# A change to a kernel

A Trainium2 kernel in raw Bass. Each change is traced through the code before it is run; then its result is given, and at the end why.

## The inputs

From the reference program:

~~~python
kernel_name = 'mk_gnn_ffn_d4_gnn_r32_3b1894'
~~~

The reference program's inputs, by name, type and shape:

~~~text
x: float32 [256, 768]
src: int32 [8192]
dst: int32 [8192]
edge_type_34: int32 [8192]
L0_gnn_W1: float32 [768, 6144]
L0_gnn_a_src1: float32 [8, 768]
L0_gnn_a_dst1: float32 [8, 768]
L0_gnn_b1: float32 [6144]
L0_gnn_W2: float32 [6144, 768]
L0_gnn_a_src2: float32 [1, 768]
L0_gnn_a_dst2: float32 [1, 768]
L0_gnn_b2: float32 [768]
L0_ffn_fc1_w: float32 [96, 768]
L0_ffn_fc1_b: float32 [96]
L0_ffn_fc2_w: float32 [768, 96]
L0_ffn_fc2_b: float32 [768]
L0_ffn_gate_pair: float32 [6, 2, 768]
L0_ffn_atom_in_w: float32 [5, 96, 768]
L0_ffn_atom_in_b: float32 [5, 96]
L0_ffn_atom_out_w: float32 [5, 768, 96]
L0_ffn_atom_out_b: float32 [5, 768]
L0_ffn_balance_bias: float32 [6, 2]
L1_gnn_W1: float32 [768, 6144]
L1_gnn_a_src1: float32 [8, 768]
L1_gnn_a_dst1: float32 [8, 768]
L1_gnn_b1: float32 [6144]
L1_gnn_W2: float32 [6144, 768]
L1_gnn_a_src2: float32 [1, 768]
L1_gnn_a_dst2: float32 [1, 768]
L1_gnn_b2: float32 [768]
L1_ffn_W1: float32 [512, 768]
L1_ffn_b1: float32 [512]
L1_ffn_W2: float32 [768, 512]
L1_ffn_b2: float32 [768]
L1_ffn_Wo: float32 [768, 768]
L1_ffn_bo: float32 [768]
L1_ffn_gamma: float32 [768]
L1_ffn_beta: float32 [768]
L2_gnn_W: float32 [768, 768]
L2_gnn_b: float32 [768]
L2_ffn_router_w: float32 [768, 8]
L2_ffn_router_b: float32 [8]
L2_ffn_w1: float32 [8, 768, 64]
L2_ffn_w2: float32 [8, 768, 64]
L2_ffn_w3: float32 [8, 64, 768]
L3_gnn_W_rel: float32 [34, 768, 768]
L3_gnn_W_root: float32 [768, 768]
L3_gnn_b_rgcn: float32 [768]
L3_gnn_W_gcn: float32 [768, 768]
L3_gnn_b_gcn: float32 [768]
L3_ffn_Wr: float32 [768, 8]
L3_ffn_br: float32 [8]
L3_ffn_W1: float32 [8, 768, 96]
L3_ffn_b1: float32 [8, 96]
L3_ffn_W2: float32 [8, 96, 768]
L3_ffn_b2: float32 [8, 768]
L3_ffn_ln_g: float32 [768]
L3_ffn_ln_b: float32 [768]
~~~

## The kernel

This version passes the check below. Parts that the changes do not touch are left out, as marked.

~~~python
from contextlib import ExitStack, contextmanager
import numpy as np
import concourse.bass as bass
from concourse import mybir
FP32 = mybir.dt.float32
BF16 = mybir.dt.bfloat16
FP32R = mybir.dt.float32r
INT32 = mybir.dt.int32
UINT32 = mybir.dt.uint32
ALU = mybir.AluOpType
ACT = mybir.ActivationFunctionType
AX = mybir.AxisListType
P = 128
N = 256
M = N // P
D = 768
K = D // P
E = 8192
ET = E // P
G = 4
RING = 3
HEADS = 8
REL = 34
HALF = D // 2
NONE = -1.0e30
LN_EPS = 1e-5
DUMP = REL * N * N
ROWS = REL * N + 2 * N
DUPLICATE = 256.0
EXACT = 4096.0
NCLS, ATOMS, FH = 6, 5, 96
INNER = 512
# ... lines 33 to 35 left out
    def __init__(self, eng, sem):
        self.eng, self.sem, self.base, self.n = eng, sem, 0, 0
    def __call__(self, ins):
        ins.then_inc(self.sem, 1)
        self.n += 1
        self.eng.wait_ge(self.sem, self.base + self.n)
    @contextmanager
    def loop(self, first, last, each):
        before = self.n
        with self.eng.Fori(first, last) as i:
            self.base, self.n = (i - first) * each + before, 0
            yield i
            assert self.n == each, self.n
        self.base, self.n = 0, before + (last - first) * each
def gnn_ffn_kernel(nc, t):
    ctx = ExitStack()
    with ctx:
        def sb(name, shape, dt=FP32):
            return ctx.enter_context(nc.sbuf_tensor(name, shape, dt))
        def sem(name):
            return ctx.enter_context(nc.semaphore(name))
# ... lines 57 to 82 left out
        tril = sb("tril", [P, P])
        zero = sb("zero", [P, 512], BF16)
        zrow = sb("zrow", [P, N])
        iota = sb("iota", [P, N], BF16)
# ... lines 87 to 145 left out
        def batches(buf, n):
            return buf[:, 0:RING * G * n // 2].bitcast(BF16).rearrange("p (a g n) -> p a g n", a=RING, g=G)
        all_src, all_dst = batches(spare, N + REL), batches(a_bc[:, :, :].rearrange("p a n -> p (a n)"), N)
        hrow = prob[0:FH + 1, 0, :]
        bank = [ctx.enter_context(nc.psum_tensor(f"bank{i}", [P, 512], FP32)) for i in range(8)]
        table = nc.dram_tensor("table", (ROWS, N), FP32, kind="Internal").ap()
        cells = table.rearrange("r (n o) -> (r n) o", o=1)
        key_rows = nc.dram_tensor("key_rows", (ET // G, G * P), FP32, kind="Internal").ap()
# ... lines 154 to 163 left out
        dve_step, pool_step, act_step = sem("dve_step"), sem("pool_step"), sem("act_step")
# ... lines 165 to 182 left out
        atoms_kept, atoms_t = sem("atoms_kept"), sem("atoms_t")
        g_mm, g_kept, g_high, g_low, g_out = [sem("gcn_" + s) for s in ("mm", "kept", "high", "low", "out")]
        rw_high, rw_low = sem("rw_high"), sem("rw_low")
        r_count, r_mm, r_high, r_low, r_out, r_acc = [sem("rel_" + s) for s in ("count", "mm", "high", "low", "out", "acc")]
        x_many, x_type, x_rows, x_ready = [sem(s) for s in ("x_many", "x_type", "x_rows", "x_ready")]
        w_gathered, ld_excess = [sem("w_gathered_0"), sem("w_gathered_1")], sem("ld_excess")
# ... lines 189 to 191 left out
        def nth(c):
            return c - 1 if c < C_GAT[1] else c - 3
        NTH_GAT = (0, 18)
        SHAPES = {C_FFN0: (P, (3, 3), (ATOMS + 1) * FH), C_FFN0 + 1: (FH + 1, (3, 3), D), C_FFN1: (P, (3, 3), INNER),
                  C_FFN1 + 1: (P, (3, 1), D), C_FFN2: (P, (3, 3), INNER), C_FFN2 + 1: (P, (3, 3), INNER),
                  C_FFN2 + 2: (P, (3, 1), D), C_FFN3 + 1: (HID3 + 1, (3, 3), D), C_FFN3 + 2: (HID3 + 1, (1, 1), D)}
        WHOLE = (P, (3, 3), D)
        def used(c):
            return c + 3
        NCONST = 8
        LD_MID = {1: 16 * 3, 2: 16 * 6, 3: 16 * 11}
        def row_tiles(dram, n):
            return dram.rearrange("(k p) n -> p k n", p=n)
        def flat(ap):
            return ap.rearrange("p a b -> p (a b)")
        NODE_BANKS = [[(3, 0, 512, 0), (5, 0, 256, 512)], [(6, 0, 512, 0), (7, 0, 256, 512)]]
        SUM_BANKS = [[(0, 0, 512, 0), (2, 0, 256, 512)], [(1, 0, 512, 0), (2, 256, 512, 512)]]
        TURNED = [(1, 2, 3), (2, 5, 4), (0, 1, 2), (2, 5, 4), (0, 1, 2), (0, 1, 2), (3, 4, 5), (4, 6, 7), (0, 1, 2)]
        SUMMED = [(0, SUM_BANKS[0][1]), (1, SUM_BANKS[1][1]), (0, SUM_BANKS[0][0]), (1, SUM_BANKS[1][0])]
        HT3 = [[flat(ap[0:HID3 + 1, 2 * j:2 * j + 2, :]) for ap in (hid_hi, hid_lo)] for j in range(3)] + \
              [[ap[0:HID3 + 1, 0, 0:512] for ap in (h_hi, h_lo)]]
        ZT = [flat(ap[0:FH + 1, 2:6, :])[:, 0:ATOMS * P] for ap in (hid_hi, hid_lo)]
        REL_C = [aT_hi, aT_lo]
        REL_BANKS = [[(0, 0, 512, 0), (2, 0, 256, 512)], [(1, 0, 512, 0), (6, 0, 256, 512)]]
        REL_T = [(hid_hi, hid_lo), (xT_hi, xT_lo)]
# ... lines 217 to 232 left out
            def load_chunk(c, dram):
                load(nth(c), dram, SHAPES.get(c, WHOLE))
            def load_key(b):
                sp.wait_ge(b_same, b)
                sp.dma_start(flat(key_row[:, :, :]), key_rows[bass.ds(b, 1), :].rearrange("a n -> (a n)").partition_broadcast(P)).then_inc(ld_key, 16)
            def gat(layer):
                w1, w2, n0 = t[f"L{layer}_gnn_W1"], t[f"L{layer}_gnn_W2"], NTH_GAT[layer]
                load(n0 + 1, w1[:, 0:D])
                if layer == 0:
                    sp.wait_ge(zeroed, 1)
                    sp.dma_start(table.rearrange("(p t) n -> p t n", p=P),
                                 zrow[:, :].unsqueeze(1).to_broadcast([P, ROWS // P, N])).then_inc(cleared, 16)
                with sp.Fori(0, HEADS - 1) as h:
                    load(h * 2 + (n0 + 2), w1[:, bass.ds((h + 1) * D, D)])
                    load(h * 2 + (n0 + 3), w2[bass.ds(h * D, D), :])
                    load_key(h + (HEADS * layer + 1))
                load(n0 + 2 * HEADS, w2[(HEADS - 1) * D:HEADS * D, :])
# ... lines 250 to 270 left out
                sp.dma_start(t["out"][m * P:(m + 1) * P, :], x_sb[:, m, :]).then_inc(stored, 16)
            sp.wait_ge(stored, 16 * M)
        @block.gpsimd
        def _(pool):
            step = Steps(pool, pool_step)
            pool.memset(zrow[:, :], 0.0).then_inc(zeroed, 1)
            pool.memset(ones[:, :], 1.0).then_inc(consts, 1)
            pool.memset(zero[:, :], 0.0).then_inc(consts, 1)
            pool.memset(hat[:, :], 1.0).then_inc(w_used, 2)
            pool.memset(first[:, :], 0.0).then_inc(b_taken, 1)
            for p in range(2):
                pool.memset(small[:, p:p + 1], 0.0).then_inc(w_high[p], 1)
                pool.memset(small[:, 2 + p:3 + p], 0.0).then_inc(w_low[p], 1)
            step(pool.memset(ident[:, :], 0.0))
            step(pool.memset(tril[:, :], DUPLICATE + 1.0))
            pool.affine_select(out=ident[:, :], in_=ident[:, :], compare_op=ALU.not_equal, fill=1.0, base=0,
                               pattern=[[-1, P]], channel_multiplier=1).then_inc(consts, 1)
            pool.affine_select(out=tril[:, :], in_=tril[:, :], compare_op=ALU.is_gt, fill=1.0, base=0,
                               pattern=[[-1, P]], channel_multiplier=1).then_inc(consts, 1)
            pool.iota(iota[:, :], pattern=[[1, N]], base=0, channel_multiplier=0,
                      allow_small_or_imprecise_dtypes=True).then_inc(consts, 1)
            pool.iota(pcol[:, :], pattern=[[0, 1]], base=DUMP, channel_multiplier=1,
                      allow_small_or_imprecise_dtypes=True).then_inc(consts, 1)
            pool.iota(widx[:, :], pattern=[[P, K]], base=0, channel_multiplier=1,
                      allow_small_or_imprecise_dtypes=True).then_inc(consts, 1)
            pool.iota(iota8[:, :], pattern=[[1, 8]], base=-8, channel_multiplier=0,
                      allow_small_or_imprecise_dtypes=True).then_inc(consts, 1)
            def index(b):
                pool.wait_ge(e_added, b * (16 * G) + 16)
                pool.wait_ge(b_first, b + 1)
                pool.tensor_tensor(value[:, :], first[:, :], ones[:, 0:G], ALU.mult)
                step(pool.tensor_tensor(row_f[:, :], spill[:, bass.ds(b * G, G)], again[:, :], ALU.mult))
                pool.sem_inc(b_taken, 1)
                step(pool.tensor_tensor(row_f[:, :], row_f[:, :], key[:, bass.ds(b * G, G)], ALU.add))
                pool.sem_inc(b_turn, 1)
                step(pool.tensor_copy(row_i[:, :], row_f[:, :]))
            def add(b, g):
                pool.wait_ge(e_added, b * (16 * G) + (16 * g + 16))
                pool.sem_inc(b_turn, 1)
                pool.indirect_dma_start(
                    out=cells, out_offset=bass.IndirectOffsetOnAxis(ap=row_i[:, g:g + 1], axis=0),
                    in_=value[:, g:g + 1], in_offset=None, compute_op=ALU.add).then_inc(e_added, 16)
            def batch(b):
                index(b)
                for g in range(G):
                    add(b, g)
            pool.wait_ge(consts, NCONST)
            step(pool.tensor_copy(dump_i[:, :], pcol[:, :]))
            pool.wait_ge(cleared, 16)
            pool.indirect_dma_start(
                out=cells, out_offset=bass.IndirectOffsetOnAxis(ap=dump_i[:, :], axis=0),
                in_=zrow[:, 0:1], in_offset=None, compute_op=ALU.add).then_inc(e_added, 16)
            with step.loop(0, ET // G, 3) as b:
                batch(b)
            pool.wait_ge(x_rows, 1)
            pool.tensor_copy(xrow_i[:, :], xrow_f[:, :]).then_inc(x_ready, 1)
            pool.wait_ge(x_ready, 1)
            n = nth(C_REL + REL)
            for p in range(2):
                pool.wait_ge(w_high[p], n)
                pool.wait_ge(w_low[p], n)
                for k in range(3):
                    pool.indirect_dma_start(
                        out=w_in[:, p, k, :], out_offset=None, in_=t["L3_gnn_W_rel"],
                        in_offset=bass.IndirectOffsetOnAxis(ap=xrow_i[:, 3 * p + k:3 * p + k + 1], axis=0)).then_inc(w_gathered[p], 16)
                if p == 0:
                    pool.wait_ge(e_added, 16 * ET + 16)
                    pool.wait_ge(r_count, REL - 1)
                    for m in range(M):
                        pool.indirect_dma_start(
                            out=ct[:, 0, m, :], out_offset=None, in_=table,
                            in_offset=bass.IndirectOffsetOnAxis(ap=xrow_i[:, K + m:K + m + 1], axis=0)).then_inc(ld_excess, 16)
        @block.tensor
        def _(pe):
            def mm(out, lhsT, rhs, start=True, stop=True, **kw):
                return pe.matmul(out, lhsT, rhs, start=start, stop=stop, **kw)
            def mm3(outs, lhsT, start, stop, **kw):
                for a in range(2):
                    for out, rhs in outs:
                        for b in range(2 - a):
                            last = mm(out, lhsT[a], rhs[b], start and a + b == 0, stop and a == 1, **kw)
                return last
            def part(hi, lo, *idx):
                return hi[idx], lo[idx]
            def weights(n):
                for p in range(2):
                    pe.wait_ge(w_low[p], n + 1)
            def chunk(c):
                weights(nth(c))
            def seed(banks):
                for b in banks:
                    last = mm(bank[b][:, :], zero[:, 0:P], zero[:, :], True, False, skip_group_check=True)
                return last
            def transposed(i):
                for m in range(M):
                    pe.wait_ge(ln_xn, 2 * i + m + 1)
                    for j in range(3):
                        for k in (2 * j, 2 * j + 1):
                            last = pe.transpose(bank[TURNED[i][j]][:, (k % 2) * N + m * P:(k % 2) * N + (m + 1) * P],
                                                xn[:, m, k * P:(k + 1) * P], ident[:, :])
                        if m == M - 1:
                            last.then_inc(ln_t, 1)
            def pair(mark, before, k):
                if k % 2 == 0:
                    pe.wait_ge(mark, before + k // 2 + 1)
            def nodes(m, banks, lhs, rhs, mark=None, before=0):
                n = len(lhs)
                for k in range(n):
                    if mark is not None:
                        pair(mark, before, k)
                    last = mm3([(bank[b][:, c0:c1], rhs(k, o, o + c1 - c0)) for (b, c0, c1, o) in banks[m]],
                               lhs[k], k == 0, k == n - 1)
                return last
            def add(m, lhs, rhs, end=False, mark=None, before=0):
                n = len(lhs)
                for k in range(n):
                    if mark is not None:
                        pair(mark, before, k)
                    last = mm3([(bank[b][:, c0:c1], rhs(k, o, o + c1 - c0)) for (b, c0, c1, o) in SUM_BANKS[m]],
                               lhs[k], False, end and k == n - 1, skip_group_check=True)
                return last
            def node_tile(hi, lo, m, ks):
                return [(hi[:, k, m * P:(m + 1) * P], lo[:, k, m * P:(m + 1) * P]) for k in range(ks)]
            def of_w(half, rows_=P):
                return lambda k, c0, c1: (w_hi[0:rows_, half, k, c0:c1], w_lo[0:rows_, half, k, c0:c1])
            def of_h(sm, c0, c1):
                return h_hi[:, sm, c0:c1], h_lo[:, sm, c0:c1]
            def spread(u):
                pe.wait_ge(scored, u + 1)
                for m in range(M):
                    last = mm(bank[7][:, m * P:(m + 1) * P], scal[:, m:m + 1].to_broadcast([P, P]), ident[:, :])
                last.then_inc(src_row, 1)
            def turn(u):
                pe.wait_ge(normed, u + 1)
                for sm in range(M):
                    for m in range(M):
                        last = pe.transpose(bank[7][:, sm * N + m * P:sm * N + (m + 1) * P], alpha[:, m, sm * P:(sm + 1) * P], ident[:, :])
                last.then_inc(aT_mm, 1)
            def parts_kept(u):
                pe.wait_ge(aT_low, u + 1)
                pe.wait_ge(h_low, u * 2 + 2)
            def gat(layer, between=lambda: None):
                c0, n0, b0 = C_GAT[layer], NTH_GAT[layer], layer * HEADS
                def up(h, n, first=False):
                    for m, banks in ((0, (5, 6)), (1, (3, 4))):
                        if not first:
                            pe.wait_ge(z_kept, (h + HEADS * layer) * 3 + (-2 if m == 0 else 0))
                        if m == 1 and first:
                            between()
                        for k in range(K):
                            if m == 0 and k % 3 == 0:
                                pe.wait_ge(w_low[k // 3], n + 1)
                            if m == 0 and first:
                                pair(ln_low, 6 * layer, k)
                            last = mm3([(bank[banks[j]][:, 0:HALF], part(w_hi, w_lo, slice(0, P), 0, k, slice(j * HALF, (j + 1) * HALF)))
                                        for j in range(2)],
                                       part(xT_hi, xT_lo, slice(0, P), k, slice(m * P, (m + 1) * P)), k == 0, k == K - 1)
                        last.then_inc(*((h_mm, 1) if m == 0 else (w_used, 2 if first else 1)))
                def down(h, n, i0, i1):
                    for i in range(i0, i1):
                        m, k = i // K, i % K
                        if m == 0 and k % 2 == 0:
                            pe.wait_ge(hid_low, (h + HEADS * layer) * 3 + (k // 2 + 1))
                        if m == 0 and k % 3 == 0:
                            pe.wait_ge(w_low[k // 3], n + 1)
                        last = mm3([(bank[b][:, c0_:c1], of_w(1)(k, o, o + c1 - c0_)) for (b, c0_, c1, o) in SUM_BANKS[m]],
                                   part(hid_hi, hid_lo, slice(0, P), k, slice(m * P, (m + 1) * P)), False,
                                   False, skip_group_check=True)
                    if i1 == M * K:
                        last.then_inc(w_used, 1)
                def down_last(h, n):
                    for j in range(3):
                        pe.wait_ge(hid_low, (h + HEADS * layer) * 3 + j + 1)
                    weights(n)
                    for m, (b, c0_, c1, o) in SUMMED:
                        for k in range(K):
                            last = mm3([(bank[b][:, c0_:c1], of_w(1)(k, o, o + c1 - c0_))],
                                       part(hid_hi, hid_lo, slice(0, P), k, slice(m * P, (m + 1) * P)), False,
                                       k == K - 1, skip_group_check=True)
                        if b == 1:
                            last.then_inc(w_used, 2)
                        elif (b, m) != (2, 0):
                            last.then_inc(sum_mm, 1)
                def attend(h):
                    for j, b in enumerate((5, 3, 4)):
                        for k in (2 * j, 2 * j + 1):
                            for sm in range(M):
                                last = mm3([(bank[b][:, (k % 2) * N:(k % 2 + 1) * N], part(aT_hi, aT_lo, slice(0, P), sm))],
                                           of_h(sm, k * P, (k + 1) * P), sm == 0, sm == M - 1)
                        last.then_inc(att_mm, 1)
                up(0, n0 + 1, True)
                if layer == 0:
                    pe.wait_ge(e_mask, 1)
                seed((0, 1, 2))
                spread(9 * layer)
                turn(9 * layer)
                parts_kept(9 * layer)
                attend(0)
                with pe.Fori(1, HEADS) as h:
                    up(h, h * 2 + n0)
                    down(h - 1, h * 2 + (n0 + 1), 0, 3)
                    spread(h + 9 * layer)
                    down(h - 1, h * 2 + (n0 + 1), 3, 8)
                    turn(h + 9 * layer)
                    down(h - 1, h * 2 + (n0 + 1), 8, M * K)
                    parts_kept(h + 9 * layer)
                    attend(h)
                down_last(HEADS - 1, n0 + 2 * HEADS)
                spread(HEADS + 9 * layer)
                pe.wait_ge(h_high, (HEADS + 9 * layer) * 4 + 4)
                turn(HEADS + 9 * layer)
                parts_kept(HEADS + 9 * layer)
                for m in range(M):
                    nodes(m, NODE_BANKS, [part(aT_hi, aT_lo, slice(0, P), sm, slice(m * P, (m + 1) * P)) for sm in range(M)],
                          of_h).then_inc(att2_mm, 1)
            pe.wait_ge(consts, NCONST)
            seed((0,)).then_inc(e_used, RING)
            transposed(0)
            def count():
                pe.wait_ge(key_made, 1)
                pe.transpose(bank[7][0:ET, 0:P], key[:, :], ident[:, :]).then_inc(key_turned, 1)
                seed((1,))
                def count_batch(b, a):
                    pe.wait_ge(e_hot, b + 1)
                    for g in range(G):
                        for m in range(M):
                            last = mm(bank[m][:, 0:N + REL], all_dst[:, a, g, m * P:(m + 1) * P], all_src[:, a, g, :],
                                      False, False, skip_group_check=True)
                    last.then_inc(e_used, 1)
                with pe.Fori(0, ET // G // RING) as i:
                    for a in range(RING):
                        count_batch(i * RING + a, a)
                for a in range(ET // G % RING):
                    count_batch(ET // G // RING * RING + a, a)
                for m in range(M):
                    last = mm(bank[m][:, :], zero[:, 0:P], zero[:, :], False, True, skip_group_check=True)
                last.then_inc(e_cnt, 1)
            gat(0, count)
            transposed(1)
            chunk(C_FFN0)
            for k in range(K):
                pair(ln_low, 3, k)
                last = mm3([(bank[3][0:NCLS, 0:ATOMS * FH], of_w(0)(k, FH, (ATOMS + 1) * FH))],
                           part(xT_hi, xT_lo, slice(0, P), k, slice(0, NCLS)), k == 0, k == K - 1)
            last.then_inc(f_mm[0], 1)
            for k in range(K):
                last = mm3([(bank[4][0:FH, 0:N], part(xT_hi, xT_lo, slice(0, P), k))], of_w(0)(k, 0, FH), k == 0, k == K - 1)
            last.then_inc(w_used, 1)
            pe.wait_ge(atoms_kept, 1)
            for a in range(ATOMS):
                last = pe.transpose(bank[2][0:FH, a * NCLS:(a + 1) * NCLS], atoms[:, a * FH:(a + 1) * FH], ident[0:NCLS, 0:NCLS])
            last.then_inc(atoms_t, 1)
            for sm in range(M):
                for m in range(M):
                    last = pe.transpose(bank[7][:, sm * N + m * P:sm * N + (m + 1) * P], cnt[:, 0, m, sm * P:(sm + 1) * P], ident[:, :])
            last.then_inc(e_cntT, 1)
            pe.wait_ge(f_dve[0], 3)
            mm(bank[5][0:FH + 1, 0:2 * NCLS], ones[0:NCLS, 0:FH + 1], flat(wdiag[:, :, :])).then_inc(f_mm[0], 1)
            pe.wait_ge(f_dve[0], 7)
            chunk(C_FFN0 + 1)
            hid0 = [part(hid_hi, hid_lo, slice(0, FH + 1), 0, slice(m * P, (m + 1) * P)) for m in range(M)]
            nodes(0, NODE_BANKS, [hid0[0]] + [(ZT[0][:, d * P:(d + 1) * P], ZT[1][:, d * P:(d + 1) * P]) for d in range(ATOMS)],
                  of_w(1, FH + 1)).then_inc(f_mm[0], 1)
            pe.wait_ge(e_cntT_low, 1)
            nodes(1, NODE_BANKS, [hid0[1]], of_w(1, FH + 1)).then_inc(w_used, 1)
            transposed(2)
            gat(1)
            transposed(3)
            def columns(count, half, hi, lo, ks, first_bank, marks, mark, before):
                for c in range(count):
                    for k in range(ks):
                        if c == 0:
                            pair(mark, before, k)
                        last = mm3([(bank[first_bank + c // 2][:, (c % 2) * N:(c % 2 + 1) * N], part(hi, lo, slice(0, P), k))],
                                   of_w(half)(k, c * P, (c + 1) * P), k == 0, k == ks - 1)
                    if c % 2:
                        last.then_inc(marks[c // 2], 1)
            chunk(C_FFN1)
            columns(INNER // P, 0, xT_hi, xT_lo, K, 3, (f_mm[1], w_used), ln_low, 9)
            chunk(C_FFN1 + 1)
            columns(K, 1, hid_hi, hid_lo, INNER // P, 5, (f_mm[1], f_mm[1], w_used), f_dve[1], 0)
            chunk(C_FFN1 + 2)
            nodes(0, NODE_BANKS, node_tile(xT_hi, xT_lo, 0, K), of_w(0), f_dve[1], 2).then_inc(f_mm[1], 1)
            nodes(1, NODE_BANKS, node_tile(xT_hi, xT_lo, 1, K), of_w(0)).then_inc(w_used, 1)
            def gcn(s, half, c):
                chunk(c)
                nodes(0, NODE_BANKS, node_tile(xT_hi, xT_lo, 0, K), of_w(half), ln_low, 12 + 9 * s).then_inc(g_mm, 1)
                nodes(1, NODE_BANKS, node_tile(xT_hi, xT_lo, 1, K), of_w(half)).then_inc(w_used, 1)
                pe.wait_ge(e_cntT_low, 1)
                pe.wait_ge(g_low, 2 * s + 2)
                for m in range(M):
                    nodes(m, NODE_BANKS, [part(cntT_hi, cntT_lo, slice(0, P), sm, slice(m * P, (m + 1) * P)) for sm in range(M)],
                          of_h).then_inc(g_out, 1)
            def router(s):
                pe.wait_ge(rw_low, s - 1)
                for m in range(M):
                    for k in range(K):
                        if m == 0:
                            pair(ln_low, 15 + 9 * (s - 2), k)
                        last = mm3([(bank[6][:, m * 8:(m + 1) * 8], part(rw_hi, rw_lo, slice(0, P), slice(k * 8, (k + 1) * 8)))],
                                   part(xT_hi, xT_lo, slice(0, P), k, slice(m * P, (m + 1) * P)), k == 0, k == K - 1)
                last.then_inc(f_mm[s], 1)
            transposed(4)
            gcn(0, 1, C_GCN2)
            transposed(5)
            router(2)
            for half, banks in ((0, (3, 4)), (1, (5, 7))):
                chunk(C_FFN2 + half)
                for m, b in enumerate(banks):
                    for k in range(K):
                        last = mm3([(bank[b][:, :], of_w(half)(k, 0, INNER))], part(xT_hi, xT_lo, slice(0, P), k, slice(m * P, (m + 1) * P)),
                                   k == 0, k == K - 1)
                last.then_inc(w_used, 1)
            pe.wait_ge(x_many, 1)
            mm(bank[1][:, 0:2], ones[:, :], many[:, 0:2]).then_inc(x_type, 1)
            pe.wait_ge(f_dve[2], 2)
            for j in range(2):
                for k in (2 * j, 2 * j + 1):
                    for m in range(M):
                        last = pe.transpose(bank[3 + j][:, (k % 2) * N + m * P:(k % 2) * N + (m + 1) * P],
                                            flat(neg_b[:, 2 * m:2 * m + 2, :])[:, k * P:(k + 1) * P], ident[:, :])
                last.then_inc(f_mm[2], 1)
            chunk(C_FFN2 + 2)
            nodes(0, NODE_BANKS, node_tile(hid_hi, hid_lo, 0, INNER // P), of_w(0), f_dve[2], 2).then_inc(f_mm[2], 1)
            nodes(1, NODE_BANKS, node_tile(hid_hi, hid_lo, 1, INNER // P), of_w(0)).then_inc(w_used, 1)
            transposed(6)
            def product(m, lhs, half, mark=None, before=0):
                for k in range(K):
                    if mark is not None:
                        pair(mark, before, k)
                    last = mm3([(bank[b][:, c0:c1], of_w(half)(k, o, o + c1 - c0)) for (b, c0, c1, o) in REL_BANKS[m]],
                               lhs[k], k == 0, k == K - 1)
                return last
            chunk(C_ROOT)
            pe.wait_ge(x_rows, 1)
            product(0, node_tile(xT_hi, xT_lo, 0, K), 1, ln_low, 18).then_inc(r_out, 1)
            product(1, node_tile(xT_hi, xT_lo, 1, K), 1).then_inc(w_used, 1)
            def mean(r, half):
                pe.wait_ge(r_count, r + 1)
                for j in range(3):
                    for k in (2 * j, 2 * j + 1):
                        for sm in range(M):
                            for b, h in enumerate(of_h(sm, k * P, (k + 1) * P)):
                                last = mm(bank[3 + j][:, (k % 2) * N:(k % 2 + 1) * N], h, REL_C[half][:, sm, :],
                                          sm + b == 0, sm + b == 2)
                    last.then_inc(r_mm, 1)
            def excess():
                pe.wait_ge(r_count, REL + 1)
                for j in range(3):
                    for k in (2 * j, 2 * j + 1):
                        for sm in range(M):
                            for b, h in enumerate(of_h(sm, k * P, (k + 1) * P)):
                                last = mm(bank[3 + j][:, (k % 2) * P:(k % 2 + 1) * P], h, REL_C[0][:, sm, 0:P],
                                          sm + b == 0, sm + b == 2)
                    last.then_inc(r_mm, 1)
            def relation(r, half, following):
                pe.wait_ge(r_low, r * 3 + 3)
                weights(r + nth(C_REL))
                pe.wait_ge(r_acc, r * 2 + 1)
                product(0, node_tile(*REL_T[half], 0, K), half).then_inc(r_out, 1)
                following()
                pe.wait_ge(r_acc, r * 2 + 2)
                product(1, node_tile(*REL_T[half], 1, K), half).then_inc(w_used, 1)
            pe.wait_ge(x_low, 1)
            mean(0, 0)
            with pe.Fori(0, REL // 2 - 1) as i:
                relation(i * 2, 0, lambda: mean(i * 2 + 1, 1))
                relation(i * 2 + 1, 1, lambda: mean(i * 2 + 2, 0))
            relation(REL - 2, 0, lambda: mean(REL - 1, 1))
            relation(REL - 1, 1, excess)
            pe.wait_ge(r_low, REL * 3 + 3)
            weights(REL + nth(C_REL))
            pe.wait_ge(r_acc, REL * 2 + 1)
            product(0, node_tile(*REL_T[0], 0, K), 0).then_inc(w_used, 1)
            transposed(7)
            gcn(1, 1, C_GCN3)
            transposed(8)
            router(3)
            chunk(C_FFN3)
            nodes(0, NODE_BANKS, node_tile(xT_hi, xT_lo, 0, K), of_w(0)).then_inc(f_mm[3], 1)
            pe.wait_ge(f_dve[3], 1)
            nodes(1, NODE_BANKS, node_tile(xT_hi, xT_lo, 1, K), of_w(0)).then_inc(w_used, 1)
            pe.wait_ge(f_dve[3], 3)
            for j in range(4):
                for e in (2 * j, 2 * j + 1):
                    for m in range(M):
                        last = pe.transpose(bank[3 + j][0:HID3 + 1, (e % 2) * N + m * P:(e % 2) * N + (m + 1) * P],
                                            ge[:, m, e, :], ident[:, :])
                last.then_inc(f_mm[3], 1)
            pe.wait_ge(f_dve[3], 7)
            chunk(C_FFN3 + 1)
            chunk(C_FFN3 + 2)
            for m in range(M):
                last = nodes(m, NODE_BANKS, [[ap[:, (e % 2) * N + m * P:(e % 2) * N + (m + 1) * P] for ap in HT3[e // 2]] for e in range(EXP3)],
                             lambda e, a, b: of_w(1 - e // K, HID3 + 1)(e if e < K else (e - K) * 3, a, b))
                last.then_inc(w_used, 1)
        @block.scalar
        def _(act):
            act.dma_start(bias_bc[:, :], t["L0_gnn_b2"].partition_broadcast(P)).then_inc(ld_bias, 16)
            act.dma_start(b1c[:, 0, :], t["L0_gnn_b1"]).then_inc(ld_const, 16)
            act.dma_start(b1c[:, 1, :], t["L1_gnn_b1"]).then_inc(ld_const, 16)
            act.dma_start(bb[:, :], t["L0_ffn_balance_bias"]).then_inc(ld_const, 16)
            act.dma_start(sbias[0:FH, 0:ATOMS + 1], t["ffn0_bias"]).then_inc(ld_const, 16)
            act.dma_start(sbias[:, 6:10], t["L1_ffn_b1"]).then_inc(ld_const, 16)
            act.dma_start(sbias[:, 10:16], t["L1_ffn_b2"]).then_inc(ld_const, 16)
            def row_bc(out, dram, mark):
                act.dma_start(out, dram.partition_broadcast(P)).then_inc(mark, 16)
            def load_heads(layer, h):
                for j, a in enumerate(("a_src1", "a_dst1")):
                    row_bc(a_bc[:, j, :], t[f"L{layer}_gnn_{a}"][bass.ds(h, 1), :].rearrange("a n -> (a n)"), ld_a)
            def load_last(layer):
                for j, a in enumerate(("a_src2", "a_dst2")):
                    row_bc(a_bc[:, j, :], t[f"L{layer}_gnn_{a}"][0, :], ld_a)
            def keep(out, ps, mark, func=ACT.Copy, **kw):
                act.activation(out, ps, func, **kw).then_inc(mark, 1)
            odd_rows = [0, 0]
            def high(n, free, half, shape=WHOLE, parts=(0, 1), loaded=None):
                rows_, tiles, cols = shape
                act.wait_ge(w_used, free)
                for p in parts:
                    act.wait_ge(w_full[p], (n if loaded is None else loaded) * 16)
                    if rows_ % 16:
                        odd_rows[p] += 16
                        act.wait_ge(w_row[p], odd_rows[p])
                    keep(w_hi[0:rows_, half, 3 * p:3 * p + tiles[p], 0:cols], w_in[0:rows_, p, 0:tiles[p], 0:cols], w_high[p])
            def high_chunk(c):
                high(nth(c), used(c - 2), c % 2, SHAPES.get(c, WHOLE), loaded=nth(c) - (1 if c > C_REL + REL else 0))
            deviations = [0]
            def deviation(*tiles):
                for m in tiles:
                    deviations[0] += 1
                    act.wait_ge(ln_var, deviations[0])
                    keep(std[:, m:m + 1], mv[:, m, 1:2], ln_std, ACT.Sqrt, bias=LN_EPS)
            def transposed(i):
                for j in range(3):
                    act.wait_ge(ln_t, 3 * i + j + 1)
                    keep(flat(xT_hi[:, 2 * j:2 * j + 2, :]), bank[TURNED[i][j]][:, :], ln_high)
            def attend(u, ahead):
                act.wait_ge(masked, u + 1)
                for m in range(M):
                    keep(prob[:, m, :], leaky[:, m, :], exped, ACT.Exp, bias=small[:, m:m + 1])
                ahead()
                act.wait_ge(aT_mm, u + 1)
                keep(flat(aT_hi[:, :, :]), bank[7][:, :], aT_high)
            def gat(layer, after):
                c0, n0, b0 = C_GAT[layer], NTH_GAT[layer], layer * HEADS
                def head(h, ahead, first_head=False, last_head=False):
                    u = h + 9 * layer
                    for m, banks in ((0, (5, 6)), (1, (3, 4))):
                        if m == 0:
                            act.wait_ge(h_mm, h + (HEADS * layer + 1))
                        else:
                            act.wait_ge(w_used, h * 2 + used(c0))
                        for out, mark in ((h_sb, h_kept), (h_hi, h_high)):
                            for j in range(2):
                                keep(out[:, m, j * HALF:(j + 1) * HALF], bank[banks[j]][:, 0:HALF], mark)
                    if not last_head:
                        high(h * 2 + (n0 + 2), h * 2 + (c0 + 3), 0, parts=(0,))
                    attend(u, ahead)
                    if not last_head:
                        high(h * 2 + (n0 + 2), h * 2 + (c0 + 3), 0, parts=(1,))
                    n2 = n0 + 2 * HEADS if last_head else h * 2 + (n0 + 3)
                    if last_head:
                        high(n2, h * 2 + (c0 + 4), 1)
                    a = (h + HEADS * layer) * 3
                    for j, b in enumerate((5, 3, 4)):
                        act.wait_ge(att_mm, a + (j + 1))
                        for k in (2 * j, 2 * j + 1):
                            last = act.activation(z_b[:, k, :], bank[b][:, (k % 2) * N:(k % 2 + 1) * N], ACT.Identity,
                                                  bias=b1_head[:, k:k + 1])
                        last.then_inc(z_kept, 1)
                    for j in range(3):
                        act.wait_ge(z_neg, a + (j + 1))
                        keep(neg_b[:, 2 * j:2 * j + 2, :], neg_b[:, 2 * j:2 * j + 2, :], z_exp, ACT.Exp)
                    for j in range(3):
                        act.wait_ge(elu, a + (j + 1))
                        keep(hid_hi[:, 2 * j:2 * j + 2, :], neg_b[:, 2 * j:2 * j + 2, :], hid_high)
                    if not last_head:
                        high(n2, h * 2 + (c0 + 4), 1)
                head(0, lambda: load_heads(layer, 1), first_head=True)
                with act.Fori(1, HEADS - 1) as h:
                    head(h, lambda: load_heads(layer, h + 1))
                head(HEADS - 1, lambda: load_last(layer), last_head=True)
                high(nth(c0 + 18), c0 + 17, 0, SHAPES.get(c0 + 18, WHOLE))
                for i, (m, (b, c0_, c1, o)) in enumerate(SUMMED):
                    act.wait_ge(*((w_used, used(c0 + 17)) if b == 1 else (sum_mm, 2 * layer + max(i, 1))))
                    for out, mark in ((h_sb, h_kept), (h_hi, h_high)):
                        keep(out[:, m, o:o + c1 - c0_], bank[b][:, c0_:c1], mark)
                attend(HEADS + 9 * layer, after)
                high_chunk(c0 + 19)
# ... lines 761 to 822 left out
            def gcn(s, c):
                act.wait_ge(e_dinv, 1)
                for m in range(M):
                    act.wait_ge(*((g_mm, s + 1) if m == 0 else (w_used, used(c))))
                    for out, mark in ((h_sb, g_kept), (h_hi, g_high)):
                        for (b, c0, c1, o) in NODE_BANKS[m]:
                            keep(out[:, m, o:o + c1 - c0], bank[b][:, c0:c1], mark, scale=dinv[:, m:m + 1])
# ... lines 830 to 858 left out
            def load_counts(r, half):
                act.dma_start(ct[:, half, :, :], table[bass.ds(r * N, N), :].rearrange("(m p) n -> p m n", p=P))\
                   .then_inc(ld_ct[half], 16)
            load_counts(0, 0)
            load_counts(1, 1)
            def round_means(r, half, more):
                if more:
                    act.wait_ge(r_count, r + 1)
                    load_counts(r + 2, half)
                high(r + nth(C_REL), r + used(C_REL - 2), half)
                for j in range(3):
                    act.wait_ge(r_mm, r * 3 + (j + 1))
                    keep(flat(REL_T[half][0][:, 2 * j:2 * j + 2, :]), bank[3 + j][:, :], r_high)
            with act.Fori(0, REL // 2 - 1) as i:
                for half in range(2):
                    round_means(i * 2 + half, half, True)
            for r in (REL - 2, REL - 1):
                round_means(r, r % 2, False)
            for p in range(2):
                act.wait_ge(w_gathered[p], 48)
# ... lines 879 to 906 left out
        def _(dve):
            step = Steps(dve, dve_step)
            add_, mul, mx = ALU.add, ALU.mult, ALU.max
            def tt(out, a, b, op):
                return dve.tensor_tensor(out, a, b, op)
            def ts(out, a, s1, op0, s2=None, op1=None):
                return dve.tensor_scalar(out, a, s1, s2, op0, op1) if op1 is not None else dve.tensor_scalar(out, a, s1, None, op0)
            def dot(out, a, b, acc, op0=mul, op1=add_):
                return dve.tensor_tensor_reduce(out=out, in0=a, in1=b, scale=1.0, scalar=0.0, op0=op0, op1=op1, accum_out=acc)
            def low_of(out, whole, high_, mark):
                tt(out, whole, high_.bitcast(FP32), ALU.subtract).then_inc(mark, 1)
            def low(n, half, shape=WHOLE, parts=(0, 1)):
                rows_, tiles, cols = shape
                for p in parts:
                    dve.wait_ge(w_high[p], n + 1)
                    low_of(w_lo[0:rows_, half, 3 * p:3 * p + tiles[p], 0:cols], w_in[0:rows_, p, 0:tiles[p], 0:cols],
                           w_hi[0:rows_, half, 3 * p:3 * p + tiles[p], 0:cols], w_low[p])
            def low_chunk(c, parts=(0, 1)):
                low(nth(c), c % 2, SHAPES.get(c, WHOLE), parts)
            moments_taken = [0]
            def moments(buf, m):
                for j in range(2):
                    last = dve.bn_stats(stats[:, m, j, :], buf[:, m, j * HALF:(j + 1) * HALF])
                step(last)
                dve.bn_aggr(mv[:, m, :], flat(stats[:, m, :, :])).then_inc(ln_var, 1)
                moments_taken[0] += 1
                dve.wait_ge(ln_std, moments_taken[0])
                step(dve.reciprocal(rstd[:, m:m + 1], std[:, m:m + 1]))
# ... lines 935 to 946 left out
            def normalise(m):
                moments(x_sb, m)
                ts(xn[:, m, :], x_sb[:, m, :], mv[:, m, 0:1], ALU.subtract, rstd[:, m:m + 1], mul).then_inc(ln_xn, 1)
            def transposed(i):
                for j in range(3):
                    dve.wait_ge(ln_high, 3 * i + j + 1)
                    low_of(flat(xT_lo[:, 2 * j:2 * j + 2, :]), bank[TURNED[i][j]][:, :], flat(xT_hi[:, 2 * j:2 * j + 2, :]), ln_low)
            def turned(i, bias=None):
                dve.wait_ge(ln_xn, 2 * i + 2)
                transposed(i)
                if bias is not None:
                    dve.wait_ge(ld_bias, 16 * (bias + 1))
                    for m in range(M):
                        last = tt(x_sb[:, m, :], x_sb[:, m, :], bias_bc[:, :], add_)
                    step(last)
            def scores(u, layer, ahead, together=False):
                dve.wait_ge(ld_a, u * 32 + 32)
                def h_parts(m):
                    dve.wait_ge(h_high, u * 4 + (m + 3 if together else 2 * m + 2))
                    low_of(h_lo[:, m, :], h_sb[:, m, :], h_hi[:, m, :], h_low)
# ... lines 967 to 979 left out
                step(dve.scalar_tensor_tensor(flat(leaky[:, :, :]), flat(score[:, :, :]), 0.2, flat(score[:, :, :]), mul, mx))
                dve.tensor_reduce(small[:, 0:M], leaky[:, :, :], AX.X, mx, negate=True).then_inc(masked, 1)
                h_parts(1)
                for m in range(M):
# ... lines 984 to 1006 left out
            def gat(layer):
                c0, n0 = C_GAT[layer], NTH_GAT[layer]
                step(ts(flat(mask[:, :, :]), flat(cnt[:, layer, :, :]), 0.0, ALU.is_equal, NONE, mul))
                def head(h, first_head=False, last_head=False):
                    b = h + HEADS * layer
                    step(dve.tensor_copy(b1_head[:, :], b1c[:, layer, bass.ds(h * K, K)]))
                    scores(h + 9 * layer, layer, lambda: None if last_head else low(h * 2 + (n0 + 2), 0, parts=(0,)))
                    if last_head:
                        low(n0 + 2 * HEADS, 1)
                    else:
                        low(h * 2 + (n0 + 2), 0, parts=(1,))
                    a = (h + HEADS * layer) * 3
                    for j in range(3):
                        dve.wait_ge(z_kept, a + (j + 1))
                        ts(flat(neg_b[:, 2 * j:2 * j + 2, :]), flat(z_b[:, 2 * j:2 * j + 2, :]), 0.0, ALU.min).then_inc(z_neg, 1)
                    for j in range(3):
                        dve.wait_ge(z_exp, a + (j + 1))
                        dve.scalar_tensor_tensor(flat(neg_b[:, 2 * j:2 * j + 2, :]), flat(neg_b[:, 2 * j:2 * j + 2, :]), -1.0,
                                                 flat(z_b[:, 2 * j:2 * j + 2, :]), add_, mx).then_inc(elu, 1)
                    if not last_head:
                        batch_firsts(b)
                    for j in range(3):
                        dve.wait_ge(hid_high, a + (j + 1))
                        low_of(hid_lo[:, 2 * j:2 * j + 2, :], neg_b[:, 2 * j:2 * j + 2, :], hid_hi[:, 2 * j:2 * j + 2, :], hid_low)
                    if last_head:
                        batch_firsts(b)
                    else:
                        low(h * 2 + (n0 + 3), 1)
                head(0, first_head=True)
                with step.loop(1, HEADS - 1, 9 + layer) as h:
                    head(h)
                head(HEADS - 1, last_head=True)
                low_chunk(c0 + 18)
                scores(HEADS + 9 * layer, layer, lambda: None, together=True)
                low_chunk(c0 + 19, parts=(0,))
                def stream(m):
                    dve.wait_ge(att2_mm, 2 * layer + m + 1)
                    return to_stream(m)
                both(stream)
            def to_stream(m):
                for (b, c0, c1, o) in NODE_BANKS[m]:
                    last = tt(x_sb[:, m, o:o + c1 - c0], x_sb[:, m, o:o + c1 - c0], bank[b][:, c0:c1], add_)
                return last
# ... lines 1050 to 1138 left out
            def ffn0_out(m):
                dve.wait_ge(*((f_mm[0], 3) if m == 0 else (w_used, used(C_FFN0 + 1))))
                return to_stream(m)
# ... lines 1142 to 1144 left out
            def plus_beta():
                for m in range(M):
                    last = tt(x_sb[:, m, :], x_sb[:, m, :], beta_bc[:, :], add_)
                step(last)
# ... lines 1149 to 1182 left out
            for m in range(M):
                dve.wait_ge(*((f_mm[1], 4) if m == 0 else (w_used, used(C_FFN1 + 2))))
                step(affine_out(m, True))
                normalise(m)
            def gcn_low(s):
                for m in range(M):
                    dve.wait_ge(g_kept, 4 * s + 2 * m + 2)
                    dve.wait_ge(g_high, 4 * s + 2 * m + 2)
                    low_of(h_lo[:, m, :], h_sb[:, m, :], h_hi[:, m, :], g_low)
                dve.wait_ge(rw_high, s + 1)
                low_of(rw_lo[:, :], rw[:, :], rw_hi[:, :], rw_low)
            def gcn_out(s):
                def stream(m):
                    dve.wait_ge(g_out, 2 * s + m + 1)
                    for (b, c0, c1, o) in NODE_BANKS[m]:
                        xs = x_sb[:, m, o:o + c1 - c0]
                        last = dve.scalar_tensor_tensor(xs, bank[b][:, c0:c1], dinv[:, m:m + 1], xs, mul, add_)
                    return last
                both(stream)
# ... lines 1202 to 1206 left out
            def bc(ap):
                return ap.to_broadcast([P, M, 8])
            i8 = iota8[:, :].unsqueeze(1).to_broadcast([P, M, 8])
            def first_max(p, o):
                step(dve.tensor_reduce(lg[:, o, :, 0], lg[:, p, :, :], AX.X, mx))
                step(tt(lg[:, o + 1, :, :], lg[:, p, :, :], bc(lg[:, o, :, 0:1]), ALU.is_equal))
                step(tt(lg[:, o + 1, :, :], lg[:, o + 1, :, :], i8, mul))
                step(dve.tensor_reduce(lg[:, o + 2, :, 0], lg[:, o + 1, :, :], AX.X, ALU.min))
                step(tt(lg[:, o + 3, :, :], i8, bc(lg[:, o + 2, :, 0:1]), ALU.is_equal))
# ... lines 1216 to 1254 left out
            def counts(half, landed):
                dve.wait_ge(ld_ct[half], landed)
                ts(flat(REL_C[half][:, :, :]), flat(ct[:, half, :, :]), EXACT, ALU.min).then_inc(r_count, 1)
            def excess(landed):
                dve.wait_ge(ld_excess, landed)
                step(ts(flat(prob[:, :, :]), flat(ct[:, 0, :, :]), -EXACT, add_, 0.0, mx))
                tt(REL_C[0][:, :, 0:P], prob[:, :, 0:P], prob[:, :, P:N], add_).then_inc(r_count, 1)
            def summed(u, m):
                dve.wait_ge(*((r_out, u + 1) if m == 0 else (w_used, u + used(C_ROOT))))
            def root(m):
                summed(0, m)
                for (b, c0, c1, o) in REL_BANKS[m]:
                    last = tt(xn[:, m, o:o + c1 - c0], bank[b][:, c0:c1], hbias_bc[:, o:o + c1 - c0], add_)
                last.then_inc(r_acc, 1)
            def weighted(m, banks, weight):
                for (b, c0, c1, o) in banks:
                    xs = xn[:, m, o:o + c1 - c0]
                    last = dve.scalar_tensor_tensor(xs, bank[b][:, c0:c1], weight, xs, mul, add_)
                return last
            def accumulate(r, m):
                summed(r + 1, m)
                weighted(m, REL_BANKS[m], rinv[:, m, bass.ds(r, 1)]).then_inc(r_acc, 1)
            def mean_low(r, half):
                for j in range(3):
                    dve.wait_ge(r_high, r * 3 + (j + 1))
                    low_of(flat(REL_T[half][1][:, 2 * j:2 * j + 2, :]), bank[3 + j][:, :],
                           flat(REL_T[half][0][:, 2 * j:2 * j + 2, :]), r_low)
# ... lines 1282 to 1348 left out
            for m in range(M):
                dve.wait_ge(w_used, used(C_FFN3 + 1 + m))
                affine_out(m, False).then_inc(out_ready, 1)
                dve.wait_ge(out_ready, m + 1)
def kernel(**inputs):
# ... lines 1354 to 1357 left out
    def put(name, v):
        arrays[name] = np.ascontiguousarray(v)
# ... lines 1360 to 1385 left out
    put("ffn3_out", np.concatenate([a["L3_ffn_W2"], a["L3_ffn_b2"][:, None, :]], 1).reshape(-1, D))
    nc = bacc.Bacc("TRN2", target_bir_lowering=False, num_devices=1)
    t = {}
    for name, v in arrays.items():
        t[name] = nc.dram_tensor(name, v.shape, mybir.dt.from_np(v.dtype), kind="ExternalInput").ap()
    t["out"] = nc.dram_tensor("out", (N, D), FP32, kind="ExternalOutput").ap()
# ... lines 1392 to 1395 left out
~~~

## The check

Each version is built for the chip and then run in the instruction-level simulator with its race detector on. The run must end, and the outputs must be finite and agree with the reference within bounds. A version can fail by a data race, a semaphore race, a deadlock, NaN or inf, wrong values, a read of memory that it has not written, or a refusal by the build. The simulator fills memory that was never written with NaN and refuses most reads of bytes that still belong to an earlier tile. The race detector takes semaphore waits and drains, with what follows from them, as order. Queue order serves between TensorE's matmuls and transposes, except in the row-tile case below; on another engine it does not order a compute instruction's write after an earlier compute instruction's read, whatever the distance. It also counts as data races, when nothing orders them, two engines on one PSUM bank and 32-partition quadrant, reads included; two matmuls from different row tiles of one tiling mode into one bank and quadrant; and two Pool instructions in which different Q7 cores both read or both write the same 16 partitions, the cores being counted from each operand's start partition. A wait on an engine's compute instruction covers its earlier compute instructions. Most reads of SBUF or PSUM bytes last written under another tensor's name are refused, padding included.

## Change 1, to the kernel above

~~~diff
--- before.py
+++ after.py
@@ -361,8 +361,12 @@
                 for b in banks:
                     last = mm(bank[b][:, :], zero[:, 0:P], zero[:, :], True, False, skip_group_check=True)
                 return last
-            def transposed(i):
-                for m in range(M):
+            def idle(b, n):
+                for _ in range(n):
+                    mm(bank[b][:, :], zero[:, 0:P], zero[:, :])
+            def transposed(i, b=4, n=(0, 0)):
+                for m in range(M):
+                    idle(b, n[m])
                     pe.wait_ge(ln_xn, 2 * i + m + 1)
                     for j in range(3):
                         for k in (2 * j, 2 * j + 1):
@@ -439,6 +443,8 @@
                     if i1 == M * K:
                         last.then_inc(w_used, 1)
                 def down_last(h, n):
+                    for _ in range(26):
+                        mm(bank[1][:, :], zero[:, 0:P], zero[:, :], False, False, skip_group_check=True)
                     for j in range(3):
                         pe.wait_ge(hid_low, (h + HEADS * layer) * 3 + j + 1)
                     weights(n)
@@ -463,7 +469,9 @@
                     pe.wait_ge(e_mask, 1)
                 seed((0, 1, 2))
                 spread(9 * layer)
+                seed((0,) * 22)
                 turn(9 * layer)
+                seed((0,) * 5)
                 parts_kept(9 * layer)
                 attend(0)
                 with pe.Fori(1, HEADS) as h:
@@ -476,7 +484,9 @@
                     parts_kept(h + 9 * layer)
                     attend(h)
                 down_last(HEADS - 1, n0 + 2 * HEADS)
+                idle(4, 4)
                 spread(HEADS + 9 * layer)
+                idle(4, 20)
                 pe.wait_ge(h_high, (HEADS + 9 * layer) * 4 + 4)
                 turn(HEADS + 9 * layer)
                 parts_kept(HEADS + 9 * layer)
@@ -486,6 +496,7 @@
             pe.wait_ge(consts, NCONST)
             seed((0,)).then_inc(e_used, RING)
             transposed(0)
+            seed((0,) * 12)
             def count():
                 pe.wait_ge(key_made, 1)
                 pe.transpose(bank[7][0:ET, 0:P], key[:, :], ident[:, :]).then_inc(key_turned, 1)
@@ -506,7 +517,7 @@
                     last = mm(bank[m][:, :], zero[:, 0:P], zero[:, :], False, True, skip_group_check=True)
                 last.then_inc(e_cnt, 1)
             gat(0, count)
-            transposed(1)
+            transposed(1, n=(11, 0))
             chunk(C_FFN0)
             for k in range(K):
                 pair(ln_low, 3, k)
@@ -526,6 +537,7 @@
             last.then_inc(e_cntT, 1)
             pe.wait_ge(f_dve[0], 3)
             mm(bank[5][0:FH + 1, 0:2 * NCLS], ones[0:NCLS, 0:FH + 1], flat(wdiag[:, :, :])).then_inc(f_mm[0], 1)
+            idle(0, 19)
             pe.wait_ge(f_dve[0], 7)
             chunk(C_FFN0 + 1)
             hid0 = [part(hid_hi, hid_lo, slice(0, FH + 1), 0, slice(m * P, (m + 1) * P)) for m in range(M)]
@@ -533,9 +545,9 @@
                   of_w(1, FH + 1)).then_inc(f_mm[0], 1)
             pe.wait_ge(e_cntT_low, 1)
             nodes(1, NODE_BANKS, [hid0[1]], of_w(1, FH + 1)).then_inc(w_used, 1)
-            transposed(2)
+            transposed(2, n=(16, 0))
             gat(1)
-            transposed(3)
+            transposed(3, n=(11, 0))
             def columns(count, half, hi, lo, ks, first_bank, marks, mark, before):
                 for c in range(count):
                     for k in range(ks):
@@ -556,6 +568,7 @@
                 chunk(c)
                 nodes(0, NODE_BANKS, node_tile(xT_hi, xT_lo, 0, K), of_w(half), ln_low, 12 + 9 * s).then_inc(g_mm, 1)
                 nodes(1, NODE_BANKS, node_tile(xT_hi, xT_lo, 1, K), of_w(half)).then_inc(w_used, 1)
+                idle(4, 8)
                 pe.wait_ge(e_cntT_low, 1)
                 pe.wait_ge(g_low, 2 * s + 2)
                 for m in range(M):
@@ -570,9 +583,9 @@
                         last = mm3([(bank[6][:, m * 8:(m + 1) * 8], part(rw_hi, rw_lo, slice(0, P), slice(k * 8, (k + 1) * 8)))],
                                    part(xT_hi, xT_lo, slice(0, P), k, slice(m * P, (m + 1) * P)), k == 0, k == K - 1)
                 last.then_inc(f_mm[s], 1)
-            transposed(4)
+            transposed(4, n=(22, 21))
             gcn(0, 1, C_GCN2)
-            transposed(5)
+            transposed(5, n=(12, 0))
             router(2)
             for half, banks in ((0, (3, 4)), (1, (5, 7))):
                 chunk(C_FFN2 + half)
@@ -583,6 +596,7 @@
                 last.then_inc(w_used, 1)
             pe.wait_ge(x_many, 1)
             mm(bank[1][:, 0:2], ones[:, :], many[:, 0:2]).then_inc(x_type, 1)
+            idle(1, 6)
             pe.wait_ge(f_dve[2], 2)
             for j in range(2):
                 for k in (2 * j, 2 * j + 1):
@@ -593,7 +607,7 @@
             chunk(C_FFN2 + 2)
             nodes(0, NODE_BANKS, node_tile(hid_hi, hid_lo, 0, INNER // P), of_w(0), f_dve[2], 2).then_inc(f_mm[2], 1)
             nodes(1, NODE_BANKS, node_tile(hid_hi, hid_lo, 1, INNER // P), of_w(0)).then_inc(w_used, 1)
-            transposed(6)
+            transposed(6, 1, (9, 5))
             def product(m, lhs, half, mark=None, before=0):
                 for k in range(K):
                     if mark is not None:
@@ -633,6 +647,7 @@
                 product(1, node_tile(*REL_T[half], 1, K), half).then_inc(w_used, 1)
             pe.wait_ge(x_low, 1)
             mean(0, 0)
+            idle(7, 7)
             with pe.Fori(0, REL // 2 - 1) as i:
                 relation(i * 2, 0, lambda: mean(i * 2 + 1, 1))
                 relation(i * 2 + 1, 1, lambda: mean(i * 2 + 2, 0))
@@ -644,12 +659,13 @@
             product(0, node_tile(*REL_T[0], 0, K), 0).then_inc(w_used, 1)
             transposed(7)
             gcn(1, 1, C_GCN3)
-            transposed(8)
+            transposed(8, n=(25, 0))
             router(3)
             chunk(C_FFN3)
             nodes(0, NODE_BANKS, node_tile(xT_hi, xT_lo, 0, K), of_w(0)).then_inc(f_mm[3], 1)
             pe.wait_ge(f_dve[3], 1)
             nodes(1, NODE_BANKS, node_tile(xT_hi, xT_lo, 1, K), of_w(0)).then_inc(w_used, 1)
+            idle(4, 16)
             pe.wait_ge(f_dve[3], 3)
             for j in range(4):
                 for e in (2 * j, 2 * j + 1):
~~~

### Trace

1. The diff, hunk by hunk:
- `idle(b, n)`: n matmuls of `zero` by `zero` into `bank[b][:, :]`, default start and stop True. `transposed(i, b=4, n=(0, 0))` calls `idle(b, n[m])` before each `ln_xn` wait.
- `down_last`: 26 zero matmuls into bank 1, start False, stop False.
- `gat`: `seed((0,) * 22)` after the first `spread`, `seed((0,) * 5)` after the first `turn`; `idle(4, 4)` and `idle(4, 20)` around the last `spread`.
- `seed((0,) * 12)` after `transposed(0)`.
- `transposed(1, n=(11, 0))`; `idle(0, 19)` before `f_dve[0] >= 7`; `transposed(2, n=(16, 0))`; `transposed(3, n=(11, 0))`.
- `gcn`: `idle(4, 8)` before the `e_cntT_low` wait. `transposed(4, n=(22, 21))`, `transposed(5, n=(12, 0))`.
- `idle(1, 6)` right after the `x_type` matmul into bank 1.
- `transposed(6, 1, (9, 5))`: bank 1.
- `idle(7, 7)` after `mean(0, 0)`; `transposed(8, n=(25, 0))`; `idle(4, 16)` before `f_dve[3] >= 3`.
No semaphore increment or wait is added, moved or removed.

2. Operands. `zero` is [P, 512] bf16, set by `pool.memset(zero[:, :], 0.0).then_inc(consts, 1)`; PE waits `consts >= NCONST` before everything. Output 512 fp32 is one whole 2 KiB bank, legal. No printed line rewrites `zero`.

3. Does an idle at m = 1 destroy m = 0's transposes? Only `transposed(4)` and `transposed(6)` have a non-zero second count. `TURNED[4]` is (0, 1, 2) with bank 4; `TURNED[6]` is (3, 4, 5) with bank 1. Neither bank is a target. `transposed(1)` and `transposed(3)` do target bank 4, but their counts are (11, 0), ahead of any transpose.

4. `seed((0,) * 12)`: bank 0 was seeded just before, and count matmuls come only later in `count`. `TURNED[0]` is (1, 2, 3). Zeros over zeros, no reader.

5. `gat` seeds of bank 0. In layer 0 the preceding `seed((0, 1, 2))` already follows `e_mask`. In layer 1, bank 0 was read for `TURNED[2]`; `up(0, ..., True)` runs `pair(ln_low, 6, k)`, reaching `ln_low >= 9`, which follows the VectorE reads and, through `ln_high`, the ScalarE ones. The first `down` into bank 0 is inside the Fori, after all 27 extra seeds, so no sum is cleared.

6. `down_last`: bank 1 holds `SUM_BANKS[1]` columns 0 to 512. Start False adds 0 where the bits are set, and the seed set them over the bank. ScalarE reads bank 1 only after `w_used` from the later SUMMED loop. Values stay intact.

7. `idle(4, 4)` and `idle(4, 20)`: bank 4's last reader is ScalarE's `z_b` activation for j = 2. `down_last` waits `hid_low` at a + 3, which follows `hid_high` a + 3, which ScalarE issues after that activation. After that `NODE_BANKS` uses 3, 5, 6, 7. The idles before `transposed(1)` and `transposed(3)` inherit the same cover.

8. `idle(0, 19)`: bank 0 was last read by ScalarE in SUMMED; PE waited `h_high >= (HEADS + 9 * layer) * 4 + 4` before `turn`, and ScalarE keeps `h_sb` before `h_hi` for each piece, so the reads are complete. The printed FFN0 matmuls use banks 3, 4, 2, 7, 5 and 6.

9. `transposed(2)`, bank 4: FFN0 wrote `bank[4][0:FH, 0:N]`. Its readers are in left-out lines; PE waits `f_dve[0] >= 7` and then consumes `hid_hi`/`hid_lo`, apparently derived from it. The printed lines show no conflict. `transposed(4)`: bank 4 was the second pair of `columns(INNER // P, ...)`, consumed under `f_dve[1]` waits of at least 2 and then up to 5; again readers are left out, with no visible conflict.

10. `gcn(1)`: `TURNED[7]` is (4, 6, 7), so bank 4 is read by ScalarE and VectorE. `nodes(0, ..., ln_low, 12 + 9 * s)` with s = 1 waits 22, 23, 24, and `transposed(7)` brings `ln_low` from 21 to 24. All three reads of each engine are done before `idle(4, 8)`. With s = 0, `TURNED[4]` does not use bank 4. `transposed(5)` and `transposed(8)` follow with bank 4 untouched by readers.

11. `idle(1, 6)`. The neighbours on TensorE are:
`pe.wait_ge(x_many, 1)`
`mm(bank[1][:, 0:2], ones[:, :], many[:, 0:2]).then_inc(x_type, 1)`
`idle(1, 6)`
`pe.wait_ge(f_dve[2], 2)`
Who reads `bank[1][:, 0:2]`, and is that read ahead of the idles? The product has to be read by ScalarE or VectorE, since GpSimd and DMA cannot reach PSUM. That reader's lines are left out, but the read must come after the matmul, hence after `x_type` reaches 1. Between that matmul and the first idle matmul PE waits on nothing. `x_many` precedes the matmul, so it cannot stand for the read; the `f_dve[2]` wait is after the idles.

12. The consequence on the machine: `x_type` goes to 1 when the small matmul completes. The six idles, each 512 columns with start True over the whole bank, stream directly behind it. They replace columns 0:2 on all 128 partitions with 0.0. The Trainium skill's PSUM page says a TensorE write and a ScalarE or VectorE read in one bank and quadrant at once is a collision with no arbitration. No wait on TensorE holds the six writes behind the read.

13. Before the change, what guarded bank 1? The next writer of it was `product(1, ...)` after `pe.wait_ge(x_rows, 1)`, which is downstream of the totals being used. `transposed(6, 1, (9, 5))` also writes bank 1 ahead of that wait; before its first nine idles stand the waits on `f_dve[2]`, with `ln_xn` only behind them, and whether `f_dve[2]` follows the read is in left-out lines. The gap of step 11 does not depend on that.

14. `idle(7, 7)`: bank 7 was last read as `NODE_BANKS[1]` for the stream update, before the `ln_xn` wait of `transposed(6)`; relations use 0, 2, 1, 6 and 3 to 5. `idle(4, 16)`: the FFN3 nodes write 3, 5, 6, 7 and the `ge` transposes write bank 4 later, so nothing is lost.

15. Weighing: most added matmuls land in banks with no pending reader. An exception is `idle(1, 6)`, which overwrites the `x_type` totals with no wait for their reader on any schedule. Wrong totals might follow as well, giving wrong type choices, but an unordered access pair on bank 1 is likely the fault met first. The forecast is a data race on PSUM bank 1 between TensorE's zero matmuls and the reader of the totals.

Verdict before the run: it fails with a data race (chance of passing: 4 in 100).

### Result

The version failed with a data race.

~~~text
PsumBankConflict: PSUM bank conflict (core 0): PE WRITE(bank1) and the earlier DVE READ(bank1) both use PSUM bank 1, partitions 0-31, and nothing orders them: the earlier instruction is DVE instruction #1205 and engine PE is only synchronized with DVE instructions through #1202.
Prior Instruction I-5641 : DVE TensorCopy wait:S[x_type]>=1 out=[dt.float32@rstar_set:[[2, 128], [1, 2]]] in=[dt.float32@bank1_set:[[512, 128], [1, 2]]]  update:S[dve_step]++1
Current Instruction I-2427 :  PE Matmult out=[dt.float32@bank1_set:[[512, 128], [1, 512]]] in=[dt.bfloat16@zero_set:[[512, 128], [1, 512]], dt.bfloat16@zero_set:[[512, 128], [1, 128]]] start_tensor_calc=True stop_tensor_calc=True tile_size=(128, 128) tile_position=(0, 0) 
~~~

## Trying a fix

I-2427 is an idle of `transposed(6, 1, (9, 5))`, and I-5641, DVE #1205 waiting `x_type`, reads `bank[1][:, 0:2]`; PE covers only #1202. Bank 0, drained by router(2)'s `ln_low` 18 wait, needs no reader's wait. Both `idle(1, 6)` and step 13's `transposed(6, 1, (9, 5))` move.

~~~diff
--- before.py
+++ after.py
@@ -597,5 +597,5 @@
             pe.wait_ge(x_many, 1)
             mm(bank[1][:, 0:2], ones[:, :], many[:, 0:2]).then_inc(x_type, 1)
-            idle(1, 6)
+            idle(0, 6)
             pe.wait_ge(f_dve[2], 2)
             for j in range(2):
@@ -608,5 +608,5 @@
             nodes(0, NODE_BANKS, node_tile(hid_hi, hid_lo, 0, INNER // P), of_w(0), f_dve[2], 2).then_inc(f_mm[2], 1)
             nodes(1, NODE_BANKS, node_tile(hid_hi, hid_lo, 1, INNER // P), of_w(0)).then_inc(w_used, 1)
-            transposed(6, 1, (9, 5))
+            transposed(6, 0, (9, 5))
             def product(m, lhs, half, mark=None, before=0):
                 for k in range(K):
~~~

Both idle runs now write bank 0. Its last data, `TURNED[5]`, was read by ScalarE and VectorE before `ln_low` 18, and no later matmul uses it until `product(0, ...)` starts afresh. `TURNED[6]` is 3, 4, 5, so no transpose is lost. Counts and semaphores stay the same. The remaining risk is a later idle, `idle(7, 7)`, the `gcn(1)` ones or `idle(4, 16)`, that the first stop hid; their printed waits appear to cover the reads. Chance of passing: 88 in 100.

The patched version passed the check.

The run confirms that no reported conflict is left with both groups of idles on bank 0; it was not run on a chip. The patch cures the fault and gives nothing up: all idles keep their counts, 6, 9 and 5, and no wait is added. Bank 2, read for `TURNED[5]` under the same `ln_low` wait, would likely have served as well. The `transposed(6, 0, (9, 5))` hunk was not tested alone. That no ScalarE or VectorE instruction touches bank 0 after the `TURNED[5]` reads rests partly on left-out lines, for which only the run vouches.

## Why change 1 failed

The rule, from the check and the Trainium skill's PSUM page, is that two engines on one bank and quadrant need an order, reads included. Before the change no TensorE write to bank 1 followed the sum until `product(1, ...)`, behind the `x_rows` wait.

A chip is exposed too: a colliding TensorE write and VectorE read raises an error and mostly returns wrong data; if the zeros land before the read, the sums are lost.

The trace in hindsight. The forecast before the failing run was right. What decided it stands in step 13: `transposed(6, 1, (9, 5))` writes bank 1 ahead of the `x_rows` wait, and the waits before its first nine idles do not cover the read. The message settles the reader that step 11 left open.

Steps 3, 5 and 10 hold on a recount: `TURNED`, the `ln_low` values 9 and 22 to 24, and the 27 extra seeds.

Step 9 rested on left-out readers of bank 4 ("apparently derived from it"), and step 13 on the unseen producer of `x_rows`; the run of the patched version raises nothing there. Step 13 left `transposed(6, 1, (9, 5))` open; the message settles it, since PE covers only #1202 and the read is #1205, and the patched version no longer has it on bank 1.

To carry over. When filler matmuls are added to TensorE, check for each target bank that a TensorE wait before the filler covers the last ScalarE or VectorE access, and that the filler clears no value still needed; a filler right behind a matmul whose result another engine is about to read must use another bank or quadrant, or wait for that read, unless it keeps the values (start False adding 0, as in `down_last`) and the reader waits for an increment of the filler or of a later matmul.
